# A change to a kernel

A Trainium2 kernel in Tile for eight cores. Each change is traced through the code before it is run; then its result is given, and at the end why.

## The inputs

From the reference program:

~~~python
kernel_name = 'mk_conv_seq_d2_conv_nchw256_b52492'
def setup_float32(seed: int = 0):
    np.random.seed(seed)
    _w = jnp.asarray
    def _rec_inputs():
        import jax
        import jax.numpy as jnp
        _gk = jax.random.key(0)
        x = -0.0005207 + 1.001 * jax.random.normal(jax.random.fold_in(_gk, 1), (2, 256, 64, 64), jnp.float32)
        return x
    x = _rec_inputs()
    def _L0_conv_setup():
        import jax, jax.numpy as jnp
        import numpy as np
        C = 256
        NUM_HEADS = 4
        REDUCTION = 4
        RED = C // REDUCTION
        HEAD_DIM = RED // NUM_HEADS
        SCALE = HEAD_DIM ** (-0.5)
        LN_EPS = 1e-05
        key = jax.random.key(0)
        ks = jax.random.split(key, 9)
        B, H, W = (2, 64, 64)
        x = jax.random.normal(ks[0], (B, C, H, W), dtype=jnp.float32)
        norm_w = jnp.ones((C,), jnp.float32)
        norm_b = jnp.zeros((C,), jnp.float32)
        qkv_w = jax.random.normal(ks[1], (3 * RED, C), jnp.float32) * C ** (-0.5)
        out_w = jax.random.normal(ks[2], (C, RED), jnp.float32) * RED ** (-0.5)
        conv1_w = jax.random.normal(ks[3], (C // 2, C), jnp.float32) * C ** (-0.5)
        conv1_b = jax.random.normal(ks[4], (C // 2,), jnp.float32) * 0.01
        conv2_w = jax.random.normal(ks[5], (1, C // 2), jnp.float32) * (C // 2) ** (-0.5)
        conv2_b = jax.random.normal(ks[6], (1,), jnp.float32) * 0.01
        gamma = jnp.ones((1,), jnp.float32) * 0.5
        return {'x': x, 'norm_w': norm_w, 'norm_b': norm_b, 'qkv_w': qkv_w, 'out_w': out_w, 'conv1_w': conv1_w, 'conv1_b': conv1_b, 'conv2_w': conv2_w, 'conv2_b': conv2_b, 'gamma': gamma}
    _L0_conv_all = _L0_conv_setup()
    _L0_conv_in = {k: v for k, v in _L0_conv_all.items() if k in ('norm_w', 'norm_b', 'qkv_w', 'out_w', 'conv1_w', 'conv1_b', 'conv2_w', 'conv2_b', 'gamma', )}
    del _L0_conv_all
    def _L1_conv_setup():
        import jax, jax.numpy as jnp
        import numpy as np
        HEADS = 4
        key = jax.random.key(0)
        ks = jax.random.split(key, 5)
        return {'x': jax.random.normal(ks[0], (2, 256, 64, 64), dtype=jnp.float32), 'w_qkv': jax.random.normal(ks[1], (768, 256), dtype=jnp.float32) * 0.02, 'b_qkv': jax.random.normal(ks[2], (768,), dtype=jnp.float32) * 0.02, 'w_out': jax.random.normal(ks[3], (256, 256), dtype=jnp.float32) * 0.02, 'b_out': jax.random.normal(ks[4], (256,), dtype=jnp.float32) * 0.02}
    _L1_conv_all = _L1_conv_setup()
    _L1_conv_in = {k: v for k, v in _L1_conv_all.items() if k in ('w_qkv', 'b_qkv', 'w_out', 'b_out', )}
    del _L1_conv_all
    return {
        "x": x,
        "L0_conv_norm_w": _L0_conv_in["norm_w"],
        "L0_conv_norm_b": _L0_conv_in["norm_b"],
        "L0_conv_qkv_w": _L0_conv_in["qkv_w"],
        "L0_conv_out_w": _L0_conv_in["out_w"],
        "L0_conv_conv1_w": _L0_conv_in["conv1_w"],
        "L0_conv_conv1_b": _L0_conv_in["conv1_b"],
        "L0_conv_conv2_w": _L0_conv_in["conv2_w"],
        "L0_conv_conv2_b": _L0_conv_in["conv2_b"],
        "L0_conv_gamma": _L0_conv_in["gamma"],
        "L1_conv_w_qkv": _L1_conv_in["w_qkv"],
        "L1_conv_b_qkv": _L1_conv_in["b_qkv"],
        "L1_conv_w_out": _L1_conv_in["w_out"],
        "L1_conv_b_out": _L1_conv_in["b_out"],
    }
def setup_inputs():
    return {k: jnp.asarray(v).astype(jnp.bfloat16) for k, v in setup_float32(0).items()}
~~~

## The kernel

This version passes the check below.

~~~python
from concourse import bass, mybir
from concourse.dve_ops import TENSOR_TENSOR_REDUCE
from concourse.masks import make_identity
from concourse.kernels.custom_comms.mesh import tile_mesh_allgather_device
BF = mybir.dt.bfloat16
F32 = mybir.dt.float32
ACT = mybir.ActivationFunctionType
ALU = mybir.AluOpType
AX = mybir.AxisListType
GROUPS = [list(range(8))]
class InOrder:
    def __init__(self, tc, engine):
        self._tc, self._engine = tc, engine
    def __getattr__(self, name):
        f = getattr(self._engine, name)
        def call(*a, **k):
            return self._tc.keep_in_program_order(f(*a, **k))
        return call
def input_shard_spec():
    return {}
def kernel(tc, ins, outs):
    nc = tc.nc
    x = ins["x"][:, :, :, :]
    out = outs[0][:, :, :, :]
    xr = x.rearrange("b (j p) h w -> b p j (h w)", p=128)
    outr = out.rearrange("b (j p) h w -> b p j (h w)", p=128)
    with (
        tc.sbuf_pool(name="const", bufs=1) as cp,
        tc.sbuf_pool(name="work", bufs=2) as wp,
        tc.psum_pool(name="ps", bufs=2) as pp,
    ):
        pe, dve, act = InOrder(tc, nc.tensor), InOrder(tc, nc.vector), InOrder(tc, nc.scalar)
        pid = nc.sync.partition_id()
        nc.scalar.preload_act_table_set("exp_and_others")
        def misc(shape, dt, name):
            return pp.tile(shape, dt, name=name, tag="misc", bufs=2)
        xall = [cp.tile([128, 8, 2, 512], BF, name=f"xall{b}", tag="big", bufs=2) for b in range(2)]
        def load_chunk(b, j):
            off = ((pid + j) % 8) * 512 if j else pid * 512
            nc.sync.dma_start(out=xall[b][:, j, :, :], in_=xr[b, :, :, bass.ds(off, 512)])
        wq0 = cp.tile([96, 2, 256], BF, name="wq0")
        nc.scalar.dma_start(out=wq0[:], in_=ins["L0_conv_qkv_w"].rearrange("(t p) c -> p t c", p=96))
        nwb = cp.tile([96, 256], BF, name="nwb")
        nc.scalar.dma_start(out=nwb[:], in_=ins["L0_conv_norm_w"][:].partition_broadcast(96))
        nbb = cp.tile([96, 256], BF, name="nbb")
        nc.scalar.dma_start(out=nbb[:], in_=ins["L0_conv_norm_b"][:].partition_broadcast(96))
        for j in range(8):
            load_chunk(0, j)
        ident = cp.tile([128, 128], BF, name="ident")
        make_identity(nc, ident[:])
        mhalf = cp.tile([128, 4], F32, name="mhalf")
        nc.gpsimd.memset(mhalf[:], -0.5)
        ones = cp.tile([128, 1], BF, name="ones")
        nc.vector.memset(ones[:], 1.0 / 256)
        gam = cp.tile([128, 1], BF, name="gam")
        ow0 = cp.tile([128, 2, 64], BF, name="ow0")
        c1 = cp.tile([128, 256], BF, name="c1")
        b1 = cp.tile([128, 1], BF, name="b1")
        w2 = cp.tile([128, 1], BF, name="w2")
        b2 = cp.tile([128, 1], BF, name="b2")
        wqk = cp.tile([128, 3, 2, 256], BF, name="wqk")
        bq1 = cp.tile([128, 3, 2], BF, name="bq1")
        wo = cp.tile([128, 2, 4, 2, 64], BF, name="wo")
        bo = cp.tile([128, 2], BF, name="bo")
        def late_loads():
            ld = nc.sync.dma_start
            ld(out=gam[:], in_=ins["L0_conv_gamma"][:].partition_broadcast(128))
            ld(out=ow0[:], in_=ins["L0_conv_out_w"].rearrange("(t p) r -> p t r", p=128))
            ld(out=c1[:], in_=ins["L0_conv_conv1_w"][:, :])
            ld(out=b1[:], in_=ins["L0_conv_conv1_b"][:].unsqueeze(1))
            ld(out=w2[:], in_=ins["L0_conv_conv2_w"].rearrange("a o -> o a"))
            ld(out=b2[:], in_=ins["L0_conv_conv2_b"][:].partition_broadcast(128))
            wsrc = ins["L1_conv_w_qkv"].rearrange("(q e s d) c -> e d s q c", q=2, e=2, s=3)
            bsrc = ins["L1_conv_b_qkv"].rearrange("(q e s d) -> e d s q", q=2, e=2, s=3)
            for e in range(2):
                for s in range(3):
                    ld(out=wqk[64 * e:64 * e + 64, s], in_=wsrc[e, :, s])
                    ld(out=bq1[64 * e:64 * e + 64, s, :], in_=bsrc[e, :, s, :])
            for dup in range(2):
                for t in range(2):
                    ld(out=wo[:, t, :, dup, :], in_=ins["L1_conv_w_out"][128 * t:128 * t + 128, :].rearrange("p (h r) -> p h r", h=4))
            ld(out=bo[:], in_=ins["L1_conv_b_out"].rearrange("(t p) -> p t", p=128))
        w1 = cp.tile([96, 2, 256], F32, name="w1")
        wm = cp.tile([96, 2], F32, name="wm")
        wc = cp.tile([96, 2, 256], BF, name="wc")
        wT = cp.tile([128, 2, 257], BF, name="wT")
        wTk = wT[:, :, 0:128].rearrange("p t (h e) -> p t h e", h=4)
        dve.memset(wT[:, :, 0:193], 0.0)
        dve.memset(wT[:, :, 192:193], 1.0 / 256)
        kT = [cp.tile([128, 8, 512], BF, name=f"kT{b}") for b in range(2)]
        v0 = [cp.tile([128, 32, 4, 17], BF, name=f"v0{b}") for b in range(2)]
        qT = [cp.tile([128, 512], BF, name=f"qT{b}") for b in range(2)]
        rst = [cp.tile([128, 32], F32, name=f"rst{b}") for b in range(2)]
        stg = cp.tile([128, 4, 4, 32], BF, name="stg")
        padm = cp.tile([96, 4, 32], BF, name="padm")
        dve.memset(stg[:], 0.0)
        dve.memset(padm[:], 0.0)
        for b in range(2):
            dve.memset(v0[b][:, :, :, 16:17], 0.25)
        for t in range(2):
            dve.custom_op(TENSOR_TENSOR_REDUCE, out=w1[:, t, :], in0=wq0[:, t, :], in1=nwb[:], s0=0.0, s1=1.0, accum_out=wm[:, t:t + 1])
        dve.tensor_scalar_mul(wm[:], wm[:], 1.0 / 256)
        for t in range(2):
            dve.tensor_scalar(wc[:, t, :], w1[:, t, :], wm[:, t:t + 1], None, op0=ALU.subtract)
        xsq00 = wp.tile([128, 2, 512], BF, name="xsq", bufs=1)
        act.activation(xsq00[:], xall[0][:, 0, :, :], ACT.Square)
        pt = misc([128, 2, 192], BF, "pt")
        for ct in range(2):
            for t in range(2):
                pe.transpose(pt[:, ct, 96 * t:96 * t + 96], wc[:, t, 128 * ct:128 * ct + 128], ident[:96, :96])
        dve.tensor_copy(wT[:, :, 128:192], pt[:, :, 128:192])
        act.copy(wT[:, :, 193:257], pt[:, :, 0:64])
        dve.tensor_copy(wTk[:, :, :, 0:16], pt[:, :, 64:128].rearrange("p t (h d) -> p t h d", h=4))
        bcol = cp.tile([96, 2], F32, name="bcol")
        bcolb = cp.tile([96, 2], BF, name="bcolb")
        bqc = cp.tile([128, 1], F32, name="bqc")
        brow = cp.tile([128, 64], F32, name="brow")
        def bias_q():
            for t in range(2):
                dve.custom_op(TENSOR_TENSOR_REDUCE, out=w1[:, t, :], in0=wq0[:, t, :], in1=nbb[:], s0=0.0, s1=1.0, accum_out=bcol[:, t:t + 1])
            dve.tensor_copy(bcolb[:], bcol[:])
            dve.tensor_copy(padm[0:64, :, 0:16], ident[0:64, 0:64].rearrange("p (h d) -> p h d", h=4))
            pb = pp.tile([128, 1], F32, name="pbq", tag="acc", bufs=2)
            pe.matmul(pb[:], padm[:].rearrange("p h e -> p (h e)"), bcolb[:, 0:1], start=True, stop=True)
            dve.tensor_copy(bqc[:], pb[:])
        def bias_v():
            bb = cp.tile([96, 128], BF, name="bb")
            dve.tensor_copy(bb[:], bcol[:, 1:2].to_broadcast([96, 128]))
            pb = misc([128, 96], F32, "pb")
            pe.matmul(pb[:], bb[:], ident[:96, :96], start=True, stop=True)
            dve.tensor_copy(brow[:], pb[:, 32:96])
        def chunk_k(b, j, xsq=None, tag="misc"):
            xc = xall[b][:, j, :, :]
            if xsq is None:
                xsq = wp.tile([128, 2, 512], BF, name="xsq", bufs=1)
                dve.tensor_mul(xsq[:], xc, xc)
            pk = pp.tile([128, 512], F32, name="pk0", tag=tag, bufs=2)
            for ct in range(2):
                pe.matmul(pk[:], wT[:, ct, 0:128], xc[:, ct, :], start=(ct == 0), stop=(ct == 1))
            dve.tensor_copy(kT[b][:, j, :], pk[:])
            return xsq
        def chunk_v(b, j, xsq):
            xc = xall[b][:, j, :, :]
            pst = misc([128, 4, 66], F32, "pst")
            for blk in range(4):
                sl = slice(128 * blk, 128 * blk + 128)
                for ct in range(2):
                    pe.matmul(pst[:, blk, 65:66], xsq[:, ct, sl], wT[:, ct, 192:193], start=(ct == 0), stop=(ct == 1))
                for ct in range(2):
                    pe.matmul(pst[:, blk, 0:65], xc[:, ct, sl], wT[:, ct, 128:193], start=(ct == 0), stop=(ct == 1))
            sx = wp.tile([128, 4], F32, name="sx")
            dve.tensor_copy(sx[:], pst[:, :, 64])
            msq = wp.tile([128, 4], F32, name="msq")
            dve.scalar_tensor_tensor(msq[:], sx[:], 16.0, sx[:], op0=ALU.mult, op1=ALU.mult)
            var = wp.tile([128, 4], F32, name="var")
            dve.scalar_tensor_tensor(var[:], pst[:, :, 65], 16.0, msq[:], op0=ALU.mult, op1=ALU.subtract)
            dve.tensor_scalar(var[:], var[:], 0.0, 16e-5, op0=ALU.max, op1=ALU.add)
            nc.gpsimd.tensor_tensor(rst[b][:, 4 * j:4 * j + 4], var[:], mhalf[:], op=ALU.pow)
            return pst
        def rb(b, j):
            return rst[b][:, 4 * j:4 * j + 4].unsqueeze(2).unsqueeze(3).to_broadcast([128, 4, 4, 16])
        def chunk_ve(b, j, pst):
            dve.tensor_mul(v0[b][:, 4 * j:4 * j + 4, :, 0:16], pst[:, :, 0:64].rearrange("p k (h d) -> p k h d", h=4), rb(b, j))
        def q_mm(b):
            pq = misc([128, 4, 64], F32, "pq0")
            xc = xall[b][:, 0, :, :]
            for blk in range(4):
                for ct in range(2):
                    pe.matmul(pq[:, blk, :], xc[:, ct, 128 * blk:128 * blk + 128], wT[:, ct, 193:257], start=(ct == 0), stop=(ct == 1))
            return pq
        def q_fin(b, pq):
            dve.tensor_mul(stg[:, :, :, 0:16], pq[:].rearrange("p k (h d) -> p k h d", h=4), rb(b, 0))
            ptq = misc([128, 512], BF, "ptq")
            for blk in range(4):
                pe.transpose(ptq[:, 128 * blk:128 * blk + 128], stg[:, blk, :, :].rearrange("p h d -> p (h d)"), ident[:])
            dve.tensor_scalar(qT[b][:], ptq[:], 4.0, bqc[:, 0:1], op0=ALU.mult, op1=ALU.add)
        o0 = {}
        acc0 = {}
        def s_l0(b, mt, hp):
            s = pp.tile([128, 2, 512], F32, name="s", tag="s", bufs=2)
            for e in range(2):
                r = slice(32 * (2 * hp + e), 32 * (2 * hp + e) + 32)
                pe.matmul(s[:, e, :], kT[b][r, mt // 4, 128 * (mt % 4):128 * (mt % 4) + 128],
                                 qT[b][r, :], start=True, stop=True, **({"tile_position": (96, 0)} if r.start == 96 else {}))
            return s
        def exp_(s, scale):
            p = wp.tile([128, 2, 512], BF, name="p", tag="p", bufs=4)
            act.activation(p[:], s[:], ACT.Exp, scale=scale)
            return p
        def av_l0(b, mt, hp, p):
            if mt == 0 and hp == 0:
                acc0[b] = pp.tile([128, 4, 4, 17], F32, name="acc0", tag="acc", bufs=2)
            acc = acc0[b]
            for e in range(2):
                h = 2 * hp + e
                for blk in range(4):
                    pe.matmul(acc[:, blk, h, :], p[:, e, 128 * blk:128 * blk + 128], v0[b][:, mt, h, :],
                                     start=(mt == 0 and h == 0 and blk == 0), stop=(mt == 31), skip_group_check=True)
            if mt == 31 and hp == 1:
                rs = wp.tile([128, 4, 4], F32, name="rs0")
                dve.reciprocal(rs[:], acc[:, :, :, 16])
                on = wp.tile([128, 4, 4, 16], F32, name="on0")
                dve.tensor_mul(on[:], acc[:, :, :, 0:16], rs[:].unsqueeze(3).to_broadcast([128, 4, 4, 16]))
                o0[b] = on
        def transpose_into(dst_fn, blocks):
            for i in range(0, len(blocks), 4):
                g = blocks[i:i + 4]
                pt = misc([128, 4, 128], BF, "ptw")
                for k, src in enumerate(g):
                    pe.transpose(pt[:, k, :], src, ident[:])
                dst_fn(i, len(g), pt)
        owT = cp.tile([64, 2, 128], BF, name="owT")
        c1T = cp.tile([128, 2, 128], BF, name="c1T")
        wqT = cp.tile([128, 3, 2, 2, 128], BF, name="wqT")
        woT = cp.tile([128, 4, 2, 128], BF, name="woT")
        bvrow = cp.tile([128, 256], F32, name="bvrow")
        def later_weights():
            dve.tensor_scalar_mul(ow0[:], ow0[:], gam[:, 0:1])
            pt = misc([64, 2, 128], BF, "pto")
            for t in range(2):
                pe.transpose(pt[:, t, :], ow0[:, t, :], ident[:])
            dve.tensor_copy(owT[:], pt[:])
            def cpc(i, n, pt):
                dve.tensor_copy(c1T[:], pt[:, 0:2, :])
            transpose_into(cpc, [c1[:, 128 * t:128 * t + 128] for t in range(2)])
        def later_weights2():
            wf = wqT[:].rearrange("p s q t o -> p (s q t) o")
            def cpq(i, n, pt):
                dve.tensor_copy(wf[:, i:i + n, :], pt[:, 0:n, :])
            transpose_into(cpq, [wqk[:, s, q, 128 * t:128 * t + 128] for s in range(3) for q in range(2) for t in range(2)])
            wof = woT[:].rearrange("p h t c -> p (h t) c")
            def cpo(i, n, pt):
                dve.tensor_copy(wof[:, i:i + n, :], pt[:, 0:n, :])
            transpose_into(cpo, [wo[:, t, h, :, :].rearrange("p e r -> p (e r)") for h in range(4) for t in range(2)])
            bvb = cp.tile([128, 2, 128], BF, name="bvb")
            dve.tensor_copy(bvb[:], bq1[:, 2, :].unsqueeze(2).to_broadcast([128, 2, 128]))
            pbv = misc([128, 256], F32, "pbv")
            for q in range(2):
                pe.matmul(pbv[:, 128 * q:128 * q + 128], bvb[:, q, :], ident[:], start=True, stop=True)
            dve.tensor_copy(bvrow[:], pbv[:])
        dyn = {}
        def dyn_proj(b):
            pd = misc([128, 512], F32, "pd")
            for ct in range(2):
                pe.matmul(pd[:], c1T[:, ct, :], xall[b][:, 0, ct, :], start=(ct == 0), stop=(ct == 1))
            d1 = wp.tile([128, 512], BF, name="d1")
            dve.tensor_scalar(d1[:], pd[:], b1[:, 0:1], 0.0, op0=ALU.add, op1=ALU.max)
            pdy = misc([128, 4], F32, "pdy")
            for blk in range(4):
                pe.matmul(pdy[:, blk:blk + 1], d1[:, 128 * blk:128 * blk + 128], w2[:], start=True, stop=True)
            dy = wp.tile([128, 4], F32, name="dy")
            dve.tensor_scalar(dy[:], pdy[:], b2[:, 0:1], None, op0=ALU.add)
            dyn[b] = dy
        x1 = [cp.tile([128, 2, 512], BF, name=f"x1{b}") for b in range(2)]
        q1 = [cp.tile([128, 2, 512], BF, name=f"q1{b}") for b in range(2)]
        pay = [cp.tile([128, 2064], BF, name=f"pay{b}") for b in range(2)]
        qs = [cp.tile([128, 8, 2, 8, 8], BF, name=f"qs{b}") for b in range(2)]
        qr = [cp.tile([128, 8, 2, 8, 8], BF, name=f"qr{b}") for b in range(2)]
        gat = [cp.tile([128, 8, 2064], BF, name=f"gat{b}") for b in range(2)]
        def l1_init(b):
            nc.gpsimd.memset(pay[b][:, 1024:2064].rearrange("p (k h d) -> p k h d", k=4, h=4)[:, :, :, 64:65], 1.0)
        def l0_out(b):
            ob = wp.tile([128, 4, 64], BF, name="ob")
            on = o0[b][:].rearrange("p k h d -> p k (h d)")
            dve.tensor_add(on, on, brow[:].unsqueeze(1).to_broadcast([128, 4, 64]))
            dve.tensor_mul(ob[:], on, dyn[b][:].unsqueeze(2).to_broadcast([128, 4, 64]))
            pt = misc([64, 512], BF, "pto0")
            for blk in range(4):
                pe.transpose(pt[:, 128 * blk:128 * blk + 128], ob[:, blk, :], ident[:])
            oT = wp.tile([64, 512], BF, name="oT0")
            dve.tensor_copy(oT[:], pt[:])
            for t in range(2):
                px = misc([128, 512], F32, "px")
                pe.matmul(px[:], owT[:, t, :], oT[:], start=True, stop=False)
                pe.matmul(px[:], ident[:], xall[b][:, 0, t, :], start=False, stop=True)
                th = wp.tile([128, 512], F32, name="th", bufs=1)
                act.activation(th[:], px[:], ACT.Tanh, scale=0.5)
                dve.tensor_scalar(x1[b][:, t, :], th[:], 0.5, 0.5, op0=ALU.mult, op1=ALU.add)
        def l1_proj(b):
            for q in range(2):
                pk = misc([128, 512], F32, "pk")
                for ct in range(2):
                    pe.matmul(pk[:], wqT[:, 1, q, ct, :], x1[b][:, ct, :], start=(ct == 0), stop=(ct == 1))
                dve.tensor_copy(pay[b][:, 512 * q:512 * q + 512], pk[:])
            wv = wqT[:, 2]
            pv4 = pay[b][:, 1024:2064].rearrange("p (k h d) -> p k h d", k=4, h=4)
            for k2 in range(2):
                pv = misc([128, 2, 256], F32, "pv")
                for kk in range(2):
                    blk = 2 * k2 + kk
                    for ct in range(2):
                        pe.matmul(pv[:, kk, :].rearrange("p (q o) -> p q o", q=2), x1[b][:, ct, 128 * blk:128 * blk + 128],
                                         wv[:, :, ct, :], start=(ct == 0), stop=(ct == 1))
                dve.tensor_add(pv4[:, 2 * k2:2 * k2 + 2, :, 0:64], pv[:].rearrange("p k (h d) -> p k h d", h=4),
                                     bvrow[:].rearrange("p (h d) -> p h d", h=4).unsqueeze(1).to_broadcast([128, 2, 4, 64]))
            for q in range(2):
                pq = misc([128, 512], F32, "pq")
                for ct in range(2):
                    pe.matmul(pq[:], wqT[:, 0, q, ct, :], x1[b][:, ct, :], start=(ct == 0), stop=(ct == 1))
                dve.tensor_scalar(qs[b][:, :, q, :, :].rearrange("p S i o -> p o S i"),
                                        pq[:].rearrange("p (o S i) -> p o S i", o=8, S=8), bq1[:, 0, q:q + 1], None, op0=ALU.add)
            with tc.collective(replica_groups=GROUPS, shared_outs=[gat[b][:], qr[b][:]], sems=1) as cc:
                (recv,) = cc.sems
                i1 = cc.remote_dma_broadcast_einops(gat[b][:], pay[b][:], remote_sem=recv, repeat="R p f -> S p R f")
                i2 = cc.remote_dma_broadcast_einops(qr[b][:].rearrange("p R q i o -> p R (q i o)"), qs[b][:].rearrange("p S q i o -> p S (q i o)"),
                                                    remote_sem=recv, rearrange="R p S f -> S p R f")
                cc.wait_inc(recv, i1 + i2, acquire=[gat[b][:], qr[b][:]])
        def l1_recv(b):
            for q in range(2):
                dve.tensor_copy(q1[b][:, q, :].rearrange("p (i R o) -> p i R o", i=8, R=8),
                                      qr[b][:, :, q, :, :].rearrange("p R i o -> p i R o"))
        y = [cp.tile([128, 2, 512], BF, name=f"y{b}") for b in range(2)]
        yg = {}
        acc1 = {}
        ob1 = {}
        def s_l1(b, q, mt):
            r, blk = divmod(mt, 4)
            s = pp.tile([128, 2, 512], F32, name="s", tag="s", bufs=2)
            for e in range(2):
                w = slice(64 * e, 64 * e + 64)
                pe.matmul(s[:, e, :], gat[b][w, r, 512 * q + 128 * blk:512 * q + 128 * blk + 128],
                                 q1[b][w, q, :], start=True, stop=True)
            return s
        def av_l1(b, q, mt, p):
            r, blk = divmod(mt, 4)
            if mt == 0:
                acc1[b, q] = [pp.tile([128, 4, 65], F32, name="acc1", tag="acc", bufs=2) for e in range(2)]
                if q == 0:
                    ob1[b] = wp.tile([128, 4, 4, 64], BF, name="ob1", bufs=1)
            accs = acc1[b, q]
            for e in range(2):
                vo = 1024 + blk * 260 + (2 * q + e) * 65
                for nb in range(4):
                    pe.matmul(accs[e][:, nb, :], p[:, e, 128 * nb:128 * nb + 128], gat[b][:, r, vo:vo + 65],
                                     start=(mt == 0 and nb == 0), stop=(mt == 31), skip_group_check=True)
            if mt == 31:
                for e in range(2):
                    rs = wp.tile([128, 4], F32, name="rs1")
                    dve.reciprocal(rs[:], accs[e][:, :, 64])
                    dve.tensor_mul(ob1[b][:, 2 * q + e, :, :], accs[e][:, :, 0:64], rs[:].unsqueeze(2).to_broadcast([128, 4, 64]))
        def l1_out(b):
            ob = ob1[b]
            for t in range(2):
                for e in range(2):
                    py = misc([128, 4, 64], F32, "py")
                    for h in range(4):
                        pe.matmul(py[:], woT[64 * e:64 * e + 64, h, t, :], ob[64 * e:64 * e + 64, h, :, :],
                                         start=(h == 0), stop=(h == 3))
                    pos = lambda a: a[:, t, :].rearrange("p (k e d) -> p k e d", k=4, e=2)[:, :, e, :]
                    dve.scalar_tensor_tensor(pos(y[b]), py[:], bo[:, t:t + 1], pos(x1[b]), op0=ALU.add, op1=ALU.add)
            yg[b] = cp.tile([128, 8, 1024], BF, name=f"yg{b}", tag="big", bufs=2)
            tile_mesh_allgather_device(tc, yg[b][:], y[b][:].rearrange("p t n -> p (t n)"), "R p f -> S p R f", replica_groups=GROUPS)
            for t in range(2):
                nc.sync.dma_start(out=outr[b, :, t, :].rearrange("p (r n) -> p r n", r=8),
                                  in_=yg[b][:].rearrange("p r (t n) -> p r t n", t=2)[:, :, t, :])
        groups = []
        for b in range(2):
            for mt in range(32):
                for hp in range(2):
                    groups.append((lambda b=b, mt=mt, hp=hp: s_l0(b, mt, hp), lambda p, b=b, mt=mt, hp=hp: av_l0(b, mt, hp, p), rst[b][:, mt:mt + 1]))
        for b in range(2):
            for q in range(2):
                for mt in range(32):
                    groups.append((lambda b=b, q=q, mt=mt: s_l1(b, q, mt), lambda p, b=b, q=q, mt=mt: av_l1(b, q, mt, p), 0.125))
        fill = {}
        def at(g, *fs):
            fill.setdefault(g, []).extend(fs)
        pend = {}
        def chunk_at(g, b, j):
            def f1():
                pend["x", b, j] = chunk_k(b, j)
            def f2():
                pend["v", b, j] = chunk_v(b, j, pend.pop(("x", b, j)))
                if j == 0:
                    pend["q", b] = q_mm(b)
            def f3():
                chunk_ve(b, j, pend.pop(("v", b, j)))
                if j == 0:
                    q_fin(b, pend.pop(("q", b)))
            at(g, f1)
            at(g + 1, f2)
            at(g + 2, f3)
        for j in range(1, 8):
            chunk_at(8 * j - 8, 0, j)
        for j in range(8):
            chunk_at(8 * j + 4 if j < 7 else 57, 1, j)
        at(0, late_loads)
        for j in range(8):
            at(1, lambda j=j: load_chunk(1, j))
        at(39, bias_v)
        at(40, later_weights, lambda: dyn_proj(0))
        at(50, later_weights2)
        at(54, lambda: l1_init(0), lambda: l1_init(1))
        at(64, lambda: l0_out(0))
        at(66, lambda: l1_proj(0))
        at(90, lambda: dyn_proj(1))
        at(110, lambda: l1_recv(0))
        at(176, lambda: l1_recv(1))
        at(128, lambda: l0_out(1))
        at(130, lambda: l1_proj(1))
        at(193, lambda: l1_out(0))
        pst = chunk_v(0, 0, xsq00)
        pq = q_mm(0)
        chunk_k(0, 0, xsq00, "acc")
        bias_q()
        q_fin(0, pq)
        chunk_ve(0, 0, pst)
        N = len(groups)
        ss = {g: groups[g][0]() for g in range(2)}
        for g in range(N):
            p = exp_(ss.pop(g), groups[g][2])
            if g + 2 < N:
                ss[g + 2] = groups[g + 2][0]()
            groups[g][1](p)
            for f in fill.get(g, []):
                f()
        l1_out(1)
~~~

## The check

Each version is built for the chip and then run in the instruction-level simulator with its race detector on. The run must end, and the outputs must be finite and agree with the reference within bounds. A version can fail by a data race, a semaphore race, a deadlock, NaN or inf, wrong values, a read of memory that it has not written, or a refusal by the build. The simulator fills memory that was never written with NaN and refuses most reads of bytes that still belong to an earlier tile. Tile gives a tile its slot at its first write; tiles of one tag take their slots in the order in which the code first writes them, while other ready work may be reordered; a deadlock over slots is found when the kernel is built.

## Change 1, to the kernel above

~~~diff
--- before.py
+++ after.py
@@ -34,10 +34,13 @@
         nc.scalar.preload_act_table_set("exp_and_others")
         def misc(shape, dt, name):
             return pp.tile(shape, dt, name=name, tag="misc", bufs=2)
-        xall = [cp.tile([128, 8, 2, 512], BF, name=f"xall{b}", tag="big", bufs=2) for b in range(2)]
+        xall = cp.tile([128, 8, 2, 512], BF, name="xall")
+        xown = cp.tile([128, 2, 512], BF, name="xown")
+        def xch(b, j):
+            return xall[:, j, :, :] if b == 0 else xown[:]
         def load_chunk(b, j):
             off = ((pid + j) % 8) * 512 if j else pid * 512
-            nc.sync.dma_start(out=xall[b][:, j, :, :], in_=xr[b, :, :, bass.ds(off, 512)])
+            nc.sync.dma_start(out=xch(b, j), in_=xr[b, :, :, bass.ds(off, 512)])
         wq0 = cp.tile([96, 2, 256], BF, name="wq0")
         nc.scalar.dma_start(out=wq0[:], in_=ins["L0_conv_qkv_w"].rearrange("(t p) c -> p t c", p=96))
         nwb = cp.tile([96, 256], BF, name="nwb")
@@ -46,12 +49,16 @@
         nc.scalar.dma_start(out=nbb[:], in_=ins["L0_conv_norm_b"][:].partition_broadcast(96))
         for j in range(8):
             load_chunk(0, j)
+        load_chunk(1, 0)
         ident = cp.tile([128, 128], BF, name="ident")
         make_identity(nc, ident[:])
         mhalf = cp.tile([128, 4], F32, name="mhalf")
         nc.gpsimd.memset(mhalf[:], -0.5)
-        ones = cp.tile([128, 1], BF, name="ones")
-        nc.vector.memset(ones[:], 1.0 / 256)
+        zero = cp.tile([128, 512], BF, name="zero")
+        dve.memset(zero[:], 0.0)
+        pw = pp.tile([128, 2, 512], F32, name="s", tag="s", bufs=2)
+        for i in range(9):
+            pe.matmul(pw[:, i % 2, :], zero[:, 0:128], zero[:], start=True, stop=True)
         gam = cp.tile([128, 1], BF, name="gam")
         ow0 = cp.tile([128, 2, 64], BF, name="ow0")
         c1 = cp.tile([128, 256], BF, name="c1")
@@ -83,37 +90,48 @@
         w1 = cp.tile([96, 2, 256], F32, name="w1")
         wm = cp.tile([96, 2], F32, name="wm")
         wc = cp.tile([96, 2, 256], BF, name="wc")
-        wT = cp.tile([128, 2, 257], BF, name="wT")
-        wTk = wT[:, :, 0:128].rearrange("p t (h e) -> p t h e", h=4)
-        dve.memset(wT[:, :, 0:193], 0.0)
-        dve.memset(wT[:, :, 192:193], 1.0 / 256)
-        kT = [cp.tile([128, 8, 512], BF, name=f"kT{b}") for b in range(2)]
-        v0 = [cp.tile([128, 32, 4, 17], BF, name=f"v0{b}") for b in range(2)]
-        qT = [cp.tile([128, 512], BF, name=f"qT{b}") for b in range(2)]
-        rst = [cp.tile([128, 32], F32, name=f"rst{b}") for b in range(2)]
-        stg = cp.tile([128, 4, 4, 32], BF, name="stg")
+        wT = cp.tile([128, 2, 193], BF, name="wT")
+        dve.memset(wT[:, :, 128:129], 1.0 / 256)
+        kT0 = cp.tile([128, 8, 512], BF, name="kT0")
+        v00 = cp.tile([128, 32, 4, 17], BF, name="v00")
+        pay0 = cp.tile([128, 784], BF, name="pay0")
+        gat0 = cp.tile([128, 8, 784], BF, name="gat0")
+        qT = [cp.tile([128, 2, 512], BF, name=f"qT{b}") for b in range(2)]
+        stg = [cp.tile([128, 4, 4, 32], BF, name=f"stg{i}") for i in range(2)]
         padm = cp.tile([96, 4, 32], BF, name="padm")
-        dve.memset(stg[:], 0.0)
+        hm = cp.tile([128, 2], F32, name="hm")
+        def kdst(b, j):
+            return kT0[:, j, :] if b == 0 else pay0[:, 0:512]
+        def vdst(b, j):
+            return v00[:, 4 * j:4 * j + 4, :, :] if b == 0 else pay0[:, 512:784].rearrange("p (k h d) -> p k h d", k=4, h=4)
+        def k_l0(b, mt):
+            i, k = divmod(mt, 4)
+            return kT0[:, i, 128 * k:128 * k + 128] if b == 0 else gat0[:, i, 128 * k:128 * k + 128]
+        def v_l0(b, mt, h):
+            i, k = divmod(mt, 4)
+            return v00[:, mt, h, :] if b == 0 else gat0[:, i, 512 + 68 * k + 17 * h:512 + 68 * k + 17 * h + 17]
+        for i in range(2):
+            dve.memset(stg[i][:], 0.0)
         dve.memset(padm[:], 0.0)
-        for b in range(2):
-            dve.memset(v0[b][:, :, :, 16:17], 0.25)
+        dve.memset(v00[:, :, :, 16:17], 0.25)
+        dve.memset(vdst(1, 0)[:, :, :, 16:17], 0.25)
+        dve.tensor_reduce(hm[:], ident[:].rearrange("p (a e d) -> p e a d", a=2, e=2), axis=AX.XY, op=ALU.add)
         for t in range(2):
             dve.custom_op(TENSOR_TENSOR_REDUCE, out=w1[:, t, :], in0=wq0[:, t, :], in1=nwb[:], s0=0.0, s1=1.0, accum_out=wm[:, t:t + 1])
         dve.tensor_scalar_mul(wm[:], wm[:], 1.0 / 256)
         for t in range(2):
             dve.tensor_scalar(wc[:, t, :], w1[:, t, :], wm[:, t:t + 1], None, op0=ALU.subtract)
         xsq00 = wp.tile([128, 2, 512], BF, name="xsq", bufs=1)
-        act.activation(xsq00[:], xall[0][:, 0, :, :], ACT.Square)
+        act.activation(xsq00[:], xch(0, 0), ACT.Square)
         pt = misc([128, 2, 192], BF, "pt")
         for ct in range(2):
             for t in range(2):
                 pe.transpose(pt[:, ct, 96 * t:96 * t + 96], wc[:, t, 128 * ct:128 * ct + 128], ident[:96, :96])
-        dve.tensor_copy(wT[:, :, 128:192], pt[:, :, 128:192])
-        act.copy(wT[:, :, 193:257], pt[:, :, 0:64])
-        dve.tensor_copy(wTk[:, :, :, 0:16], pt[:, :, 64:128].rearrange("p t (h d) -> p t h d", h=4))
+        dve.tensor_copy(wT[:, :, 0:128], pt[:, :, 64:192])
+        act.copy(wT[:, :, 129:193], pt[:, :, 0:64])
         bcol = cp.tile([96, 2], F32, name="bcol")
         bcolb = cp.tile([96, 2], BF, name="bcolb")
-        bqc = cp.tile([128, 1], F32, name="bqc")
+        bqc = cp.tile([128, 2], F32, name="bqc")
         brow = cp.tile([128, 64], F32, name="brow")
         def bias_q():
             for t in range(2):
@@ -122,66 +140,94 @@
             dve.tensor_copy(padm[0:64, :, 0:16], ident[0:64, 0:64].rearrange("p (h d) -> p h d", h=4))
             pb = pp.tile([128, 1], F32, name="pbq", tag="acc", bufs=2)
             pe.matmul(pb[:], padm[:].rearrange("p h e -> p (h e)"), bcolb[:, 0:1], start=True, stop=True)
-            dve.tensor_copy(bqc[:], pb[:])
+            dve.tensor_scalar(bqc[:], hm[:], pb[:, 0:1], None, op0=ALU.mult)
+            dve.tensor_scalar_mul(hm[:], hm[:], 4.0)
         def bias_v():
             bb = cp.tile([96, 128], BF, name="bb")
             dve.tensor_copy(bb[:], bcol[:, 1:2].to_broadcast([96, 128]))
             pb = misc([128, 96], F32, "pb")
             pe.matmul(pb[:], bb[:], ident[:96, :96], start=True, stop=True)
             dve.tensor_copy(brow[:], pb[:, 32:96])
-        def chunk_k(b, j, xsq=None, tag="misc"):
-            xc = xall[b][:, j, :, :]
-            if xsq is None:
+        def chunk_gen(b, j, xsq=None):
+            first = xsq is not None
+            xc = xch(b, j)
+            if not first:
                 xsq = wp.tile([128, 2, 512], BF, name="xsq", bufs=1)
                 dve.tensor_mul(xsq[:], xc, xc)
-            pk = pp.tile([128, 512], F32, name="pk0", tag=tag, bufs=2)
-            for ct in range(2):
-                pe.matmul(pk[:], wT[:, ct, 0:128], xc[:, ct, :], start=(ct == 0), stop=(ct == 1))
-            dve.tensor_copy(kT[b][:, j, :], pk[:])
-            return xsq
-        def chunk_v(b, j, xsq):
-            xc = xall[b][:, j, :, :]
-            pst = misc([128, 4, 66], F32, "pst")
+            if j == 0:
+                pq = pp.tile([128, 4, 64], F32, name="pq0", tag="acc" if first else "misc", bufs=2)
+                for blk in range(4):
+                    for ct in range(2):
+                        pe.matmul(pq[:, blk, :], xc[:, ct, 128 * blk:128 * blk + 128], wT[:, ct, 129:193], start=(ct == 0), stop=(ct == 1))
+                if not first:
+                    sq = wp.tile([128, 4, 64], F32, name="sq", bufs=1)
+                    dve.tensor_copy(sq[:], pq[:])
+                    pq = sq
+            yield
+            pkv = misc([128, 4, 128], F32, "pkv")
             for blk in range(4):
-                sl = slice(128 * blk, 128 * blk + 128)
                 for ct in range(2):
-                    pe.matmul(pst[:, blk, 65:66], xsq[:, ct, sl], wT[:, ct, 192:193], start=(ct == 0), stop=(ct == 1))
-                for ct in range(2):
-                    pe.matmul(pst[:, blk, 0:65], xc[:, ct, sl], wT[:, ct, 128:193], start=(ct == 0), stop=(ct == 1))
+                    pe.matmul(pkv[:, blk, :], xc[:, ct, 128 * blk:128 * blk + 128], wT[:, ct, 0:128], start=(ct == 0), stop=(ct == 1))
+                if blk == 1:
+                    yield
+            yield
+            pst = misc([128, 4, 2], F32, "pst")
+            for i, src in enumerate((xc, xsq)):
+                for blk in range(4):
+                    for ct in range(2):
+                        pe.matmul(pst[:, blk, i:i + 1], src[:, ct, 128 * blk:128 * blk + 128], wT[:, ct, 128:129], start=(ct == 0), stop=(ct == 1))
             sx = wp.tile([128, 4], F32, name="sx")
-            dve.tensor_copy(sx[:], pst[:, :, 64])
+            dve.tensor_copy(sx[:], pst[:, :, 0])
             msq = wp.tile([128, 4], F32, name="msq")
             dve.scalar_tensor_tensor(msq[:], sx[:], 16.0, sx[:], op0=ALU.mult, op1=ALU.mult)
             var = wp.tile([128, 4], F32, name="var")
-            dve.scalar_tensor_tensor(var[:], pst[:, :, 65], 16.0, msq[:], op0=ALU.mult, op1=ALU.subtract)
+            dve.scalar_tensor_tensor(var[:], pst[:, :, 1], 16.0, msq[:], op0=ALU.mult, op1=ALU.subtract)
             dve.tensor_scalar(var[:], var[:], 0.0, 16e-5, op0=ALU.max, op1=ALU.add)
-            nc.gpsimd.tensor_tensor(rst[b][:, 4 * j:4 * j + 4], var[:], mhalf[:], op=ALU.pow)
-            return pst
-        def rb(b, j):
-            return rst[b][:, 4 * j:4 * j + 4].unsqueeze(2).unsqueeze(3).to_broadcast([128, 4, 4, 16])
-        def chunk_ve(b, j, pst):
-            dve.tensor_mul(v0[b][:, 4 * j:4 * j + 4, :, 0:16], pst[:, :, 0:64].rearrange("p k (h d) -> p k h d", h=4), rb(b, j))
-        def q_mm(b):
-            pq = misc([128, 4, 64], F32, "pq0")
-            xc = xall[b][:, 0, :, :]
-            for blk in range(4):
-                for ct in range(2):
-                    pe.matmul(pq[:, blk, :], xc[:, ct, 128 * blk:128 * blk + 128], wT[:, ct, 193:257], start=(ct == 0), stop=(ct == 1))
-            return pq
-        def q_fin(b, pq):
-            dve.tensor_mul(stg[:, :, :, 0:16], pq[:].rearrange("p k (h d) -> p k h d", h=4), rb(b, 0))
-            ptq = misc([128, 512], BF, "ptq")
-            for blk in range(4):
-                pe.transpose(ptq[:, 128 * blk:128 * blk + 128], stg[:, blk, :, :].rearrange("p h d -> p (h d)"), ident[:])
-            dve.tensor_scalar(qT[b][:], ptq[:], 4.0, bqc[:, 0:1], op0=ALU.mult, op1=ALU.add)
+            rst = wp.tile([128, 4], F32, name="rst")
+            nc.gpsimd.tensor_tensor(rst[:], var[:], mhalf[:], op=ALU.pow)
+            rb = rst[:].unsqueeze(2).unsqueeze(3).to_broadcast([128, 4, 4, 16])
+            yield
+            def staged(i, src):
+                dve.tensor_mul(stg[i][:, :, :, 0:16], src.rearrange("p k (h d) -> p k h d", h=4), rb)
+            def turned(i):
+                pt = misc([128, 512], BF, "ptk") if i or not first else pp.tile([128, 512], BF, name="ptk", tag="acc", bufs=2)
+                for blk in range(4):
+                    pe.transpose(pt[:, 128 * blk:128 * blk + 128], stg[i][:, blk, :, :].rearrange("p h d -> p (h d)"), ident[:])
+                return pt
+            def masked(pt, e):
+                dve.tensor_scalar(qT[b][:, e, :], pt[:], hm[:, e:e + 1], bqc[:, e:e + 1], op0=ALU.mult, op1=ALU.add)
+            if first:
+                bias_q()
+            if j == 0:
+                staged(0, pq[:])
+                ptq = turned(0)
+            staged(1, pkv[:, :, 0:64])
+            if first:
+                masked(ptq, 0)
+            else:
+                dve.tensor_mul(vdst(b, j)[:, :, :, 0:16], pkv[:, :, 64:128].rearrange("p k (h d) -> p k h d", h=4), rb)
+            yield
+            ptk = turned(1)
+            dve.tensor_copy(kdst(b, j), ptk[:])
+            if first:
+                masked(ptq, 1)
+                dve.tensor_mul(vdst(b, j)[:, :, :, 0:16], pkv[:, :, 64:128].rearrange("p k (h d) -> p k h d", h=4), rb)
+            elif j == 0:
+                yield
+                masked(ptq, 0)
+                masked(ptq, 1)
+        def share0():
+            with tc.collective(replica_groups=GROUPS, shared_outs=[gat0[:]], sems=1) as cc:
+                (recv,) = cc.sems
+                n = cc.remote_dma_broadcast_einops(gat0[:], pay0[:], remote_sem=recv, repeat="R p f -> S p R f")
+                cc.wait_inc(recv, n, acquire=[gat0[:]])
         o0 = {}
         acc0 = {}
         def s_l0(b, mt, hp):
             s = pp.tile([128, 2, 512], F32, name="s", tag="s", bufs=2)
             for e in range(2):
-                r = slice(32 * (2 * hp + e), 32 * (2 * hp + e) + 32)
-                pe.matmul(s[:, e, :], kT[b][r, mt // 4, 128 * (mt % 4):128 * (mt % 4) + 128],
-                                 qT[b][r, :], start=True, stop=True, **({"tile_position": (96, 0)} if r.start == 96 else {}))
+                r = slice(64 * e, 64 * e + 64)
+                pe.matmul(s[:, e, :], k_l0(b, mt)[r, :], qT[b][r, hp, :], start=True, stop=True)
             return s
         def exp_(s, scale):
             p = wp.tile([128, 2, 512], BF, name="p", tag="p", bufs=4)
@@ -192,59 +238,60 @@
                 acc0[b] = pp.tile([128, 4, 4, 17], F32, name="acc0", tag="acc", bufs=2)
             acc = acc0[b]
             for e in range(2):
-                h = 2 * hp + e
+                h = 2 * e + hp
                 for blk in range(4):
-                    pe.matmul(acc[:, blk, h, :], p[:, e, 128 * blk:128 * blk + 128], v0[b][:, mt, h, :],
-                                     start=(mt == 0 and h == 0 and blk == 0), stop=(mt == 31), skip_group_check=True)
+                    pe.matmul(acc[:, blk, h, :], p[:, e, 128 * blk:128 * blk + 128], v_l0(b, mt, h),
+                                     start=(mt == 0 and hp == 0 and e == 0 and blk == 0), stop=(mt == 31), skip_group_check=True)
             if mt == 31 and hp == 1:
                 rs = wp.tile([128, 4, 4], F32, name="rs0")
                 dve.reciprocal(rs[:], acc[:, :, :, 16])
                 on = wp.tile([128, 4, 4, 16], F32, name="on0")
                 dve.tensor_mul(on[:], acc[:, :, :, 0:16], rs[:].unsqueeze(3).to_broadcast([128, 4, 4, 16]))
                 o0[b] = on
-        def transpose_into(dst_fn, blocks):
-            for i in range(0, len(blocks), 4):
-                g = blocks[i:i + 4]
-                pt = misc([128, 4, 128], BF, "ptw")
-                for k, src in enumerate(g):
-                    pe.transpose(pt[:, k, :], src, ident[:])
-                dst_fn(i, len(g), pt)
         owT = cp.tile([64, 2, 128], BF, name="owT")
         c1T = cp.tile([128, 2, 128], BF, name="c1T")
         wqT = cp.tile([128, 3, 2, 2, 128], BF, name="wqT")
         woT = cp.tile([128, 4, 2, 128], BF, name="woT")
         bvrow = cp.tile([128, 256], F32, name="bvrow")
-        def later_weights():
+        def weights_gen():
             dve.tensor_scalar_mul(ow0[:], ow0[:], gam[:, 0:1])
+            yield
+            jobs = []
             pt = misc([64, 2, 128], BF, "pto")
             for t in range(2):
                 pe.transpose(pt[:, t, :], ow0[:, t, :], ident[:])
             dve.tensor_copy(owT[:], pt[:])
-            def cpc(i, n, pt):
-                dve.tensor_copy(c1T[:], pt[:, 0:2, :])
-            transpose_into(cpc, [c1[:, 128 * t:128 * t + 128] for t in range(2)])
-        def later_weights2():
+            yield
             wf = wqT[:].rearrange("p s q t o -> p (s q t) o")
-            def cpq(i, n, pt):
-                dve.tensor_copy(wf[:, i:i + n, :], pt[:, 0:n, :])
-            transpose_into(cpq, [wqk[:, s, q, 128 * t:128 * t + 128] for s in range(3) for q in range(2) for t in range(2)])
             wof = woT[:].rearrange("p h t c -> p (h t) c")
-            def cpo(i, n, pt):
-                dve.tensor_copy(wof[:, i:i + n, :], pt[:, 0:n, :])
-            transpose_into(cpo, [wo[:, t, h, :, :].rearrange("p e r -> p (e r)") for h in range(4) for t in range(2)])
+            jobs.append((c1T[:], [c1[:, 128 * t:128 * t + 128] for t in range(2)]))
+            for sq in range(6):
+                jobs.append((wf[:, 2 * sq:2 * sq + 2, :], [wqk[:, sq // 2, sq % 2, 128 * t:128 * t + 128] for t in range(2)]))
+            for h in range(4):
+                jobs.append((wof[:, 2 * h:2 * h + 2, :], [wo[:, t, h, :, :].rearrange("p e r -> p (e r)") for t in range(2)]))
+            for dst, srcs in jobs:
+                pt = misc([128, 2, 128], BF, "ptw")
+                for k, src in enumerate(srcs):
+                    pe.transpose(pt[:, k, :], src, ident[:])
+                dve.tensor_copy(dst, pt[:])
+                yield
             bvb = cp.tile([128, 2, 128], BF, name="bvb")
             dve.tensor_copy(bvb[:], bq1[:, 2, :].unsqueeze(2).to_broadcast([128, 2, 128]))
+            yield
             pbv = misc([128, 256], F32, "pbv")
             for q in range(2):
                 pe.matmul(pbv[:, 128 * q:128 * q + 128], bvb[:, q, :], ident[:], start=True, stop=True)
             dve.tensor_copy(bvrow[:], pbv[:])
+            yield
+            bias_v()
         dyn = {}
-        def dyn_proj(b):
+        def dyn_gen(b):
             pd = misc([128, 512], F32, "pd")
             for ct in range(2):
-                pe.matmul(pd[:], c1T[:, ct, :], xall[b][:, 0, ct, :], start=(ct == 0), stop=(ct == 1))
-            d1 = wp.tile([128, 512], BF, name="d1")
+                pe.matmul(pd[:], c1T[:, ct, :], xch(b, 0)[:, ct, :], start=(ct == 0), stop=(ct == 1))
+            d1 = wp.tile([128, 512], BF, name="d1", bufs=1)
             dve.tensor_scalar(d1[:], pd[:], b1[:, 0:1], 0.0, op0=ALU.add, op1=ALU.max)
+            yield
             pdy = misc([128, 4], F32, "pdy")
             for blk in range(4):
                 pe.matmul(pdy[:, blk:blk + 1], d1[:, 128 * blk:128 * blk + 128], w2[:], start=True, stop=True)
@@ -264,24 +311,28 @@
             on = o0[b][:].rearrange("p k h d -> p k (h d)")
             dve.tensor_add(on, on, brow[:].unsqueeze(1).to_broadcast([128, 4, 64]))
             dve.tensor_mul(ob[:], on, dyn[b][:].unsqueeze(2).to_broadcast([128, 4, 64]))
+            yield
             pt = misc([64, 512], BF, "pto0")
             for blk in range(4):
                 pe.transpose(pt[:, 128 * blk:128 * blk + 128], ob[:, blk, :], ident[:])
             oT = wp.tile([64, 512], BF, name="oT0")
             dve.tensor_copy(oT[:], pt[:])
+            yield
             for t in range(2):
                 px = misc([128, 512], F32, "px")
                 pe.matmul(px[:], owT[:, t, :], oT[:], start=True, stop=False)
-                pe.matmul(px[:], ident[:], xall[b][:, 0, t, :], start=False, stop=True)
+                pe.matmul(px[:], ident[:], xch(b, 0)[:, t, :], start=False, stop=True)
                 th = wp.tile([128, 512], F32, name="th", bufs=1)
                 act.activation(th[:], px[:], ACT.Tanh, scale=0.5)
                 dve.tensor_scalar(x1[b][:, t, :], th[:], 0.5, 0.5, op0=ALU.mult, op1=ALU.add)
+                yield
         def l1_proj(b):
             for q in range(2):
                 pk = misc([128, 512], F32, "pk")
                 for ct in range(2):
                     pe.matmul(pk[:], wqT[:, 1, q, ct, :], x1[b][:, ct, :], start=(ct == 0), stop=(ct == 1))
                 dve.tensor_copy(pay[b][:, 512 * q:512 * q + 512], pk[:])
+                yield
             wv = wqT[:, 2]
             pv4 = pay[b][:, 1024:2064].rearrange("p (k h d) -> p k h d", k=4, h=4)
             for k2 in range(2):
@@ -293,12 +344,14 @@
                                          wv[:, :, ct, :], start=(ct == 0), stop=(ct == 1))
                 dve.tensor_add(pv4[:, 2 * k2:2 * k2 + 2, :, 0:64], pv[:].rearrange("p k (h d) -> p k h d", h=4),
                                      bvrow[:].rearrange("p (h d) -> p h d", h=4).unsqueeze(1).to_broadcast([128, 2, 4, 64]))
+                yield
             for q in range(2):
                 pq = misc([128, 512], F32, "pq")
                 for ct in range(2):
                     pe.matmul(pq[:], wqT[:, 0, q, ct, :], x1[b][:, ct, :], start=(ct == 0), stop=(ct == 1))
                 dve.tensor_scalar(qs[b][:, :, q, :, :].rearrange("p S i o -> p o S i"),
                                         pq[:].rearrange("p (o S i) -> p o S i", o=8, S=8), bq1[:, 0, q:q + 1], None, op0=ALU.add)
+                yield
             with tc.collective(replica_groups=GROUPS, shared_outs=[gat[b][:], qr[b][:]], sems=1) as cc:
                 (recv,) = cc.sems
                 i1 = cc.remote_dma_broadcast_einops(gat[b][:], pay[b][:], remote_sem=recv, repeat="R p f -> S p R f")
@@ -348,7 +401,7 @@
                                          start=(h == 0), stop=(h == 3))
                     pos = lambda a: a[:, t, :].rearrange("p (k e d) -> p k e d", k=4, e=2)[:, :, e, :]
                     dve.scalar_tensor_tensor(pos(y[b]), py[:], bo[:, t:t + 1], pos(x1[b]), op0=ALU.add, op1=ALU.add)
-            yg[b] = cp.tile([128, 8, 1024], BF, name=f"yg{b}", tag="big", bufs=2)
+            yg[b] = cp.tile([128, 8, 1024], BF, name="yg")
             tile_mesh_allgather_device(tc, yg[b][:], y[b][:].rearrange("p t n -> p (t n)"), "R p f -> S p R f", replica_groups=GROUPS)
             for t in range(2):
                 nc.sync.dma_start(out=outr[b, :, t, :].rearrange("p (r n) -> p r n", r=8),
@@ -357,54 +410,40 @@
         for b in range(2):
             for mt in range(32):
                 for hp in range(2):
-                    groups.append((lambda b=b, mt=mt, hp=hp: s_l0(b, mt, hp), lambda p, b=b, mt=mt, hp=hp: av_l0(b, mt, hp, p), rst[b][:, mt:mt + 1]))
+                    groups.append((lambda b=b, mt=mt, hp=hp: s_l0(b, mt, hp), lambda p, b=b, mt=mt, hp=hp: av_l0(b, mt, hp, p), 1.0))
         for b in range(2):
             for q in range(2):
                 for mt in range(32):
                     groups.append((lambda b=b, q=q, mt=mt: s_l1(b, q, mt), lambda p, b=b, q=q, mt=mt: av_l1(b, q, mt, p), 0.125))
         fill = {}
-        def at(g, *fs):
-            fill.setdefault(g, []).extend(fs)
-        pend = {}
-        def chunk_at(g, b, j):
-            def f1():
-                pend["x", b, j] = chunk_k(b, j)
-            def f2():
-                pend["v", b, j] = chunk_v(b, j, pend.pop(("x", b, j)))
-                if j == 0:
-                    pend["q", b] = q_mm(b)
-            def f3():
-                chunk_ve(b, j, pend.pop(("v", b, j)))
-                if j == 0:
-                    q_fin(b, pend.pop(("q", b)))
-            at(g, f1)
-            at(g + 1, f2)
-            at(g + 2, f3)
+        def at(g, f):
+            fill.setdefault(g, []).append(f)
+        def spread(g, gen, step=1):
+            def piece(g):
+                def f():
+                    if next(gen, at) is not at:
+                        fill.setdefault(g + step, []).insert(0, piece(g + step))
+                return f
+            at(g, piece(g))
+        def chain(*gens):
+            for gen in gens:
+                yield from gen
+                yield
         for j in range(1, 8):
-            chunk_at(8 * j - 8, 0, j)
-        for j in range(8):
-            chunk_at(8 * j + 4 if j < 7 else 57, 1, j)
+            spread(max(0, 8 * j - 9), chunk_gen(0, j))
         at(0, late_loads)
-        for j in range(8):
-            at(1, lambda j=j: load_chunk(1, j))
-        at(39, bias_v)
-        at(40, later_weights, lambda: dyn_proj(0))
-        at(50, later_weights2)
-        at(54, lambda: l1_init(0), lambda: l1_init(1))
-        at(64, lambda: l0_out(0))
-        at(66, lambda: l1_proj(0))
-        at(90, lambda: dyn_proj(1))
+        spread(18, chunk_gen(1, 0))
+        at(26, share0)
+        spread(27, chain(weights_gen(), dyn_gen(0)), 2)
+        spread(84, chain(dyn_gen(1)))
+        for b in range(2):
+            at(60 + 64 * b, lambda b=b: l1_init(b))
+            spread(67 + 64 * b, chain(l0_out(b), l1_proj(b)))
         at(110, lambda: l1_recv(0))
         at(176, lambda: l1_recv(1))
-        at(128, lambda: l0_out(1))
-        at(130, lambda: l1_proj(1))
         at(193, lambda: l1_out(0))
-        pst = chunk_v(0, 0, xsq00)
-        pq = q_mm(0)
-        chunk_k(0, 0, xsq00, "acc")
-        bias_q()
-        q_fin(0, pq)
-        chunk_ve(0, 0, pst)
+        for _ in chunk_gen(0, 0, xsq00):
+            pass
         N = len(groups)
         ss = {g: groups[g][0]() for g in range(2)}
         for g in range(N):
~~~

### Trace

1. The hunks in order.
 - `xall` becomes one 16 KiB tile for batch 0. `xown` (2 KiB) holds batch 1's own chunk, and `xch` selects between them. `load_chunk(1, 0)` moves to the start.
 - `ones` goes. `zero` and nine matmuls into an unread `pw` (tag "s") come in.
 - `wT` shrinks to 193 columns. `kT0`, `v00`, `pay0`, `gat0`, a two-plane `qT`, two `stg` tiles and the mask `hm` appear.
 - `bias_q` makes a two-column `bqc`. `chunk_gen` replaces the chunk and q functions. `share0` adds a collective.
 - `s_l0` contracts 64 partitions, and the heads become 2e+hp.
 - The weight, dyn, l0_out and l1_proj functions become generators. `yg` moves to its own name, and a `spread`/`chain` scheduler replaces `chunk_at`.

2. Weight columns. `pt` holds q at 0:64, k at 64:128 and v at 128:192. `wT[:, :, 0:128]` takes `pt[:, :, 64:192]`, column 128 is the 1/256 memset, and 129:193 takes q. All 193 columns are written. `pkv` is therefore tokens by [k 64 | v 64], and `pst` columns 0 and 1 are the means of x and x².

3. Do the scales survive? `var` is 16(var+eps), so `rst` is 1/(4σ). Previously exp carried `rst` for k; now `staged(1, pkv[:, :, 0:64])` multiplies k by it and the exp scale is 1.0, which is the same product. V keeps `rst` with its 0.25 ones column. For q, `bqc` is `hm*pb` with `hm` still 0/1, then `hm` becomes 0/4, and `masked` gives 4·q·rst+bias on the selected head. This agrees with the old formula.

4. Mask and heads. In `"p (a e d) -> p e a d"` d is 32, so hm[p,e]=1 when (p//32)%2==e. `stg` has 32 columns per head, so after the transpose head h lies on partitions 32h. `s_l0` with e and hp reads rows 64e..64e+63 and plane hp, leaving head 2e+hp. `av_l0` uses `h = 2 * e + hp`. The other head in the 64 rows meets zeros in q, and the pad rows are zero from the `stg` and `padm` memsets. The reduction writes fp32. `pb[:, 0:1]` is an fp32 pointer scalar in PSUM, beside one SBUF tensor; the Trainium skill's PSUM page exempts pointer scalars even from the one-PSUM-input limit.

5. Accumulator bits. `acc0` has 272 fp32 columns, 1088 bytes, in one bank. Start is set only at mt=0, hp=0, e=0, blk=0, the first matmul traced there. Per the PSUM page it clears the bank's bits, so later disjoint columns overwrite once and then add. In `pkv` and `pst` each start follows a finished column group, and only bits are cleared, so finished data stays. The two e matmuls write separate banks of `s`.

6. Is every K/V chunk written before its reader is traced? Chunk j starts at max(0, 8j-9) and has six pieces. Chunk 1 runs g=0..5; group 8 reads it and is issued at g=6. Chunk 2 runs 7..12, and group 16 is issued at 14. Chunk 7 runs 47..52, and group 56 is issued at 54. Each has a spare step.

7. Can the two misc slots deadlock, with `pkv` and `ptq` held across yields? The dense place is g=18..24.
 - g=18: chunk 3's piece runs first because of `insert(0, ...)`. `pkv3` holds A and `pst3` takes B. Batch 1's `pq` takes B after the DVE reads of `pst3`, then is copied to `sq`.
 - g=19: the order flips. Batch 1's `pkv` takes B after the `sq` copy; then chunk 3 reads `pkv3`, freeing A.
 - g=20: `ptk3` takes A and is copied out. Batch 1's `pkv` finishes.
 - g=21: `pst` takes A.
 - g=22: `ptq` takes A after the `pst` reads; the V multiply frees B.
 - g=23: `ptk` takes B and is copied. Chunk 4 writes only `xsq`.
 - g=24: chunk 4's `pkv` takes B, with `ptq` still in A; then `masked` frees A.
 - g=26: `pst4` takes A.

 Every slot wait points at a reader traced earlier, so there is no cycle. The one-buffer `xsq` likewise waits on earlier PE reads.

8. Later fillers against chunks. The weight pieces run at 27, 29, ..., 57, each consuming its misc tile within the piece; next to one held `pkv` and a short `pst`, two slots suffice. `dyn_gen(0)` is at 59 and 61, before `l0_out(0)` at 67. `bias_v` falls at 57, also before 67.

9. The first chunk. The acc tag sees `pq0`, `pbq`, then `ptk` after a release, then `acc0` at g=0. `bias_q` copies `pb` out before `turned(0)`, and `staged(0, pq[:])` frees `pq0`. Misc has `pkv` and `pst`, then the K transpose after `pst` is read. No stall closes on itself. `pw` is unread and frees at its last matmul.

10. The new collective. `pay0` has 512 K bytes-pairs plus 4·4·17=272 V elements, 784 in all. K is written at g=23; V and its ones column are written before that. `share0` comes at 26. `gat0` is first read when group 64 is issued at g=62, and `cc.wait_inc(..., acquire=[gat0[:]])` is traced before it. Offset `512 + 68 * k + 17 * h` matches the (k h d) packing. K and V index the same rank i, so key order does not matter. A core's send depends only on its local `pay0`, so blocked waits cannot hold back peers' sends. The semaphore internals of `tc.collective` are not printed.

11. Layer 1 timing. `l0_out(0)` uses 67..71, `l1_proj(0)` 72..77, the collective is at 78, and the receive at 110; scores are issued from 126. For batch 1 the collective is at 142, the receive at 176, and scores from 190. `o0[1]` exists at 127, before 131. `l1_init` comes at 60 and 124, before the payload sends.

12. `yg` with one buffer. Batch 1's gather must not land while batch 0's output DMAs read. The slot release depends on those DMAs, and the old kernel also let remote writes into a reused slot (that of `xall`). The ready handshake inside `tile_mesh_allgather_device` is not printed, but a release edge is what Tile generates for a reused slot. Nothing before that release needs the second gather.

13. Space. The constants sum to 183984 bytes: among them 66048 for `gat`, 16384 each for `xall` and `yg`, and 12544 for `gat0`. The work tiles come to 21824. The total is 205808, plus several hundred bytes of 32-byte padding, against about 212,800. It fits. PSUM is 4+2+2 banks.

14. Weighing. No certain or likely fault remains. The riskiest new access is the remote write of `gat0`, closed by `cc.wait_inc(recv, n, acquire=[gat0[:]])`; next is `yg`'s reuse, resting on the release edge. The forecast is a pass, with the residue on unseen collective code.

Verdict before the run: it passes the check (chance of passing: 83 in 100).

### Result

The version deadlocked.

~~~text
concourse.bass_interp.DeadlockException: Deadlock detected!
Tile gat0_206 (needed by I-1847, InstRemoteDMABroadcastHostgenTriggerAnt from kernel.py::355) is waiting for a slot of tag 'gat0' (without tag= or offset=, a tile's tag is its name) of pool 'const' (bufs=1); all of that tag's slots are held by gat0_160.
If the tiles on a line above must be live at the same time, raise bufs= for their tag or give some of them another tag.
Core 0, ins I-1849, InstRemoteDMABroadcastHostgenTriggerAnt from kernel.py::357 deadlocked waiting for instruction I-1847, InstRemoteDMABroadcastHostgenTriggerAnt from kernel.py::355 to complete in instruction I-1849
Core 0, ins I-1850, InstRemoteDMABroadcastHostgenTriggerAnt from kernel.py::358 deadlocked waiting for instruction I-1847, InstRemoteDMABroadcastHostgenTriggerAnt from kernel.py::355 to complete in instruction I-1850
Core 0, ins I-1850, InstRemoteDMABroadcastHostgenTriggerAnt from kernel.py::358 deadlocked waiting for instruction I-1849, InstRemoteDMABroadcastHostgenTriggerAnt from kernel.py::357 to start in instruction I-1850
Core 0, ins I-1851, InstRemoteWaitInc from kernel.py::360 deadlocked waiting for instruction I-1850, InstRemoteDMABroadcastHostgenTriggerAnt from kernel.py::358 to complete in instruction I-1851
Core 0, ins I-1851, InstRemoteWaitInc from kernel.py::360 deadlocked waiting for instruction I-1849, InstRemoteDMABroadcastHostgenTriggerAnt from kernel.py::357 to complete in instruction I-1851
Core 0, ins I-1851, InstRemoteWaitInc from kernel.py::360 deadlocked waiting for instruction I-1847, InstRemoteDMABroadcastHostgenTriggerAnt from kernel.py::355 to complete in instruction I-1851
Core 0, ins I-2280, InstTensorCopy from kernel.py::17 deadlocked waiting for instruction I-1850, InstRemoteDMABroadcastHostgenTriggerAnt from kernel.py::358 to complete in instruction I-2280
[cut]
~~~

## Trying a fix

The message says that `gat0_206`, needed by I-1847, waits for the one slot of tag 'gat0' in pool 'const', held by `gat0_160`. The new `name="gat0"` repeats what `name=f"gat{b}"` gives at b=0, so layer 0's `gat0` and layer 1's `gat[0]` share a tag. `l1_proj(0)` reaches its collective at g=78, but `gat0_160` is read until g=127. At g=126 `s_l1` is issued ahead of the last `av_l0` calls in TensorE program order and needs `gat[0]` and `q1[0]`, so the holder's readers never run. The listing is cut after I-2280, likely `l1_recv(0)`. Both tiles must live together, so a distinct name supplies the slot, where `bufs=2` would double 33024 bytes. `name="pay0"` repeats `name=f"pay{b}"` likewise and is renamed too.

~~~diff
--- before.py
+++ after.py
@@ -95,6 +95,6 @@
         kT0 = cp.tile([128, 8, 512], BF, name="kT0")
         v00 = cp.tile([128, 32, 4, 17], BF, name="v00")
-        pay0 = cp.tile([128, 784], BF, name="pay0")
-        gat0 = cp.tile([128, 8, 784], BF, name="gat0")
+        pay0 = cp.tile([128, 784], BF, name="paykv")
+        gat0 = cp.tile([128, 8, 784], BF, name="gatkv")
         qT = [cp.tile([128, 2, 512], BF, name=f"qT{b}") for b in range(2)]
         stg = [cp.tile([128, 4, 4, 32], BF, name=f"stg{i}") for i in range(2)]
~~~

With their own tags, the layer 1 gather no longer waits for layer 0's last reads, and the payloads have separate slots. The new cost is 12544 and 1568 bytes per partition. Padded to 32 bytes, the constants come to 184320 and the work tiles to 22016, together 206336 of about 212,800, so the space holds. What remains is a fault that the deadlock hid, in the second gather into `yg` or in values never yet compared; neither looks likely. Chance of passing: 86 in 100.

The patched version passed the check.

The run confirms that distinct names remove the deadlock and that the space holds; the patched version was not run on a chip. The TensorE leg at g=126 is recounted from the code, not shown by a printed line. The patch cures the fault for the check and keeps the whole change. It gives up 12544 and 1568 bytes per partition. Renaming the layer 1 tiles would do the same. No run tested the `pay0` rename alone.

## Why change 1 failed

The message itself gives the rule: without `tag=` or `offset=` a tile's tag is its name, so two equal names in a `bufs=1` pool are one slot if the tiles pass no `bufs=` of their own. Sharing alone only delays the later tile. It deadlocks when a last use of the earlier tile must itself wait for the later tile; here an engine kept in program order meets a use of the later tile before the last use of the earlier. The kernel before the change was protected because layer 0 had no gathered tile and no name in the pool was repeated.

On a chip. The build stops while the instructions are being ordered, so no program exists and nothing reaches a chip.

The trace in hindsight. No step compared the new names with the old ones. Step 1 listed `gat0` and `pay0` as appearing, step 10 treated `gat0` as memory of its own, and step 14, which wrongly found no certain or likely fault, called its remote write closed by `cc.wait_inc(recv, n, acquire=[gat0[:]])`. That line orders this core's later uses of the buffer after the arrival of data; it does not give `gat0` a slot of its own. Step 12 did weigh a shared name, but only for `yg`. Step 11 already had the timing that decides the case.

Step 13 is also wrong for the failing version: it counted `gat0`'s 12544 bytes beside the 66048 of `gat`, although "gat0" is one slot sized to the larger tile. It counted `pay0` beside `pay` in the same way. Both errors are overcounts, so its conclusion that the tiles fit stands. In the patched version the tiles are separate, and the separate count is right.

Step 10 also said that a core's send depends only on its local `pay0`. The message shows that the sends I-1849 and I-1850 also wait for I-1847 of `kernel.py::355`, the `with tc.collective(...)` line, and that I-1847 waits for the slot of `gat0_206`, which that line names in `shared_outs`.

Step 6's "Each has a spare step" does not hold for chunk 1: its K is written at g=5 and group 8, which reads it, is issued at g=6. The order is still right.

To carry over. When a change adds a tile without `tag=` or `offset=`, expand every f-string name and tag in that pool and look for one equal to its name; if more tiles share a tag than it has buffers, check that no use of a tile that holds a slot waits, by data or by an engine's program order, for the tile that needs the slot.
